# A change to a kernel

A Trainium2 kernel in raw Bass. Each change is traced through the code before it is run; then its result is given, and at the end why.

## The inputs

From the reference program:

~~~python
kernel_name = 'mk_macaron_d1_jaxref_r4_948a5a'
_drawn_inputs = setup_inputs
def setup_inputs(seed: int=0):
    np.random.seed(seed)
    _w = jnp.asarray
    def _L0_attn_setup():
        import jax, jax.numpy as jnp
        import numpy as np
        B, T, D, K = (4, 512, 512, 4)
        LN_EPS = 1e-05
        def _gated_scan(lam, z):
            b, t, d = z.shape
            k = lam.shape[0]
            a = jnp.broadcast_to(lam.astype(z.dtype), (b, t, d, k))
            zb = jnp.broadcast_to(z[..., None], (b, t, d, k))
            def combine(c1, c2):
                a1, b1 = c1
                a2, b2 = c2
                return (a1 * a2, b2 + a2 * b1)
            _, m = jax.lax.associative_scan(combine, (a, zb), axis=1)
            return m
        key = jax.random.key(seed)
        k_x, k_w = jax.random.split(key, 2)
        x = jax.random.normal(k_x, (B, T, D), dtype=jnp.float32)
        W = jax.random.normal(k_w, (D, D), dtype=jnp.float32) / np.sqrt(D)
        lam0 = jnp.asarray([0.999, 0.99, 0.9, 0.999], dtype=jnp.float32)
        lam_logit = jnp.log(lam0 / (1.0 - lam0))
        eta = jnp.asarray([1.0, 1.0, 1.0, 0.1], dtype=jnp.float32)
        gamma = jnp.ones((D,), dtype=jnp.float32)
        beta = jnp.zeros((D,), dtype=jnp.float32)
        return {'x': x, 'W': W, 'lam_logit': lam_logit, 'eta': eta, 'gamma': gamma, 'beta': beta}
    _L0_attn_in = _L0_attn_setup()
    def _L0_ffn_setup():
        import jax, jax.numpy as jnp
        import numpy as np
        DIM_IN = 512
        DIM_HIDDEN = 2048
        key = jax.random.key(seed)
        k_x, k_g, k_u, k_d = jax.random.split(key, 4)
        s_in = 1.0 / np.sqrt(DIM_IN)
        s_hid = 1.0 / np.sqrt(DIM_HIDDEN)
        x = jax.random.normal(k_x, (4, 512, DIM_IN), dtype=jnp.float32)
        w_gate = jax.random.uniform(k_g, (DIM_HIDDEN, DIM_IN), jnp.float32, -s_in, s_in)
        w_up = jax.random.uniform(k_u, (DIM_HIDDEN, DIM_IN), jnp.float32, -s_in, s_in)
        w_down = jax.random.uniform(k_d, (DIM_IN, DIM_HIDDEN), jnp.float32, -s_hid, s_hid)
        return {'x': x, 'w_gate': w_gate, 'w_up': w_up, 'w_down': w_down}
    _L0_ffn_in = _L0_ffn_setup()
    _d = {'L0_attn_x': _L0_attn_in['x'], 'L0_attn_W': _L0_attn_in['W'], 'L0_attn_lam_logit': _L0_attn_in['lam_logit'], 'L0_attn_eta': _L0_attn_in['eta'], 'L0_attn_gamma': _L0_attn_in['gamma'], 'L0_attn_beta': _L0_attn_in['beta'], 'L0_ffn_w_gate': _L0_ffn_in['w_gate'], 'L0_ffn_w_up': _L0_ffn_in['w_up'], 'L0_ffn_w_down': _L0_ffn_in['w_down']}
    _x0 = _d['L0_attn_x']
    _d['L0_attn_x'] = jax.random.normal(jax.random.fold_in(jax.random.key(seed), 1), (4, 512, 512), dtype=_x0.dtype)
    del _x0
    return _d
def setup_inputs(seed=0):
    import zlib
    import numpy as np
    out = dict(_drawn_inputs(seed))
    spreads = {'L0_attn_gamma': (1.0, 0.2), 'L0_attn_beta': (0.0, 0.1)}
    factors = {}
    for name, (base, spread) in spreads.items():
        noise = np.random.default_rng([zlib.crc32(name.encode()), seed]).standard_normal(out[name].shape)
        drawn = base * np.exp(spread * noise) if base else spread * noise
        out[name] = jnp.asarray(drawn.astype(out[name].dtype))
    for name, factor in factors.items():
        out[name] = (out[name] * factor).astype(out[name].dtype)
    return out
~~~

## The kernel

This version passes the check below. Parts that the changes do not touch are left out, as marked.

~~~python
from contextlib import ExitStack
import concourse.bass as bass
from concourse import mybir
F32 = mybir.dt.float32
F32R = mybir.dt.float32r
ALU = mybir.AluOpType
ACT = mybir.ActivationFunctionType
P = 128
# ... lines 9 to 14 stand in the diff
    K = lam_logit_in.shape[0]
    DT = D // P
    ST = tokens // P
    W = DT * P
    HALF = W // 2
    PH = 4
# ... lines 21 to 26 stand in the diff
            return ctx.enter_context(nc.sbuf_tensor(name, shape, dt))
        def sem(name):
            return ctx.enter_context(nc.semaphore(name))
        with nc.sbuf_tensor("xt_front", [P, 5, 4, tokens], F32), \
# ... lines 31 to 42 stand in the diff
        h_t = sb("h_t", [P, DT, tokens])
        gb = sb("gb", [P, 2, D])
        zw = sb("zw", [P, 2, W], F32R)
        ident = sb("ident", [P, P])
        lam = sb("lam", [P, K])
        lam_tmp = sb("lam_tmp", [P, 2, K])
# ... lines 49 to 64 left out
        dn_raw = gb
# ... lines 66 to 73 left out
            return k - 1
# ... lines 75 to 81 stand in the diff
            return ctx.enter_context(nc.psum_tensor(name, [P, 512], F32))
        ps_a, ps_b, ps_c = bank("ps_a"), bank("ps_b"), bank("ps_c")
# ... lines 84 to 89 stand in the diff
        def chain_bank(si):
            return ps_d[0] if si == 1 else ps_b if si % 2 else ps_a
        def p2_bank(si):
            return ps_d[1] if si == 1 else ps_a if si % 2 else ps_b
        def p5_bank(si):
            return ps_d[2] if si == 1 else ps_c
# ... lines 96 to 122 left out
        def sg(name):
            return tmp[:, {"11": 0, "12": 1, "21": 2, "22": 3}[name], :]
        def p1s(si):
            return hid1[:, 13 + si, :] if si < 2 else tmp[:, 4, :]
        def u2s(si):
            return tmp[:, 5 + si % 2, :]
# ... lines 129 to 134 stand in the diff
        def raw(l, half):
            return tmp[:, 4 * l + 2 * half:4 * l + 2 * half + 2, :]
        x_raw = {B11: raw(0, 0), B21: raw(0, 1), B22: raw(1, 1), T2: hid1[:, 0:2, :], T1: hid1[:, 2:4, :],
                 T3: hid1[:, 4:6, :], T4: hid1[:, 6:8, :]}
        b12 = raw(1, 0)
        def parts(k, op):
            if k == 0:
                return (T2, T3, T1, T4).index(op) + 1
            return 4 + 7 * (k - 1) + op + 1
        def first_part(r, part):
            op = 5 * (r // 4)
            return xt[:, op:op + 2, part, :, r % 4 * P:(r % 4 + 1) * P]
        def a21_part(u, part):
# ... lines 148 to 153 stand in the diff
            return hid1[:, (6 if j < 4 else 14) + k % 2, :]
        def zw_raw(j):
            return hid1[:, 12 + j % 2, :]
# ... lines 157 to 160 left out
        dn_raw_arrived = [sem(f"dn_raw_arrived{u}") for u in range(2)]
# ... lines 162 to 168 left out
        dn_stored = [sem(f"dn_stored{u}") for u in range(DN)]
        zw_stored = sem("zw_stored")
        items_stored = [sem(f"items_stored{u}") for u in range(2)]
        gua_loaded = [sem(f"gua_loaded{u}") for u in range(2)]
# ... lines 173 to 178 stand in the diff
        const_set = sem("const_set")
# ... lines 180 to 188 left out
        p1_done, p2_done, p3_done = sem("p1_done"), sem("p2_done"), sem("p3_done")
        p4_done, p5_done, p6_done, p7_done = sem("p4_done"), sem("p5_done"), sem("p6_done"), sem("p7_done")
# ... lines 191 to 196 stand in the diff
        silu_loaded = sem("silu_loaded")
# ... lines 198 to 208 left out
        xhi_ready = sem("xhi_ready")
# ... lines 210 to 215 stand in the diff
        lo0_ready = sem("lo0_ready")
        d1lo_ready = sem("d1lo_ready")
        zlo_ready = sem("zlo_ready")
        xlo_ready = sem("xlo_ready")
# ... lines 220 to 225 stand in the diff
        post_mv_done, post_ve_done = sem("post_mv_done"), sem("post_ve_done")
# ... lines 227 to 239 left out
        def wait(eng, semaphore, n):
            if n > 0:
                eng.wait_ge(semaphore, n)
        def dn_loads(n):
            return len(range(16 + (n - 16) % DN, n + 1, DN))
        block = ctx.enter_context(nc.Block())
        @block.sync
        def _(sp):
            x_v = x_in.rearrange("b (s p) d -> b p s d", p=P)
            out_v = out.rearrange("b (s p) d -> b p s d", p=P)
            def load_x_unit(r):
                sp.dma_start(x_tok[:, r, :], x_v[r // ST, :, r % ST, :]).then_inc(x_unit[r], 16)
            def load_stage(k):
# ... lines 253 to 259 left out
                elif k > 4:
                    last = 16 if k == 17 else k - 2
                    sp.wait_ge(gua_lo, made(last))
                    sp.wait_ge(gub_lo, made(last))
# ... lines 264 to 266 left out
                sp.dma_start(stage[u][:, 0:8:6, :],
                             w_ffn_in[2 * q + 1, :, base:base + W].rearrange("p (a n) -> p a n", a=2)
# ... lines 269 to 274 stand in the diff
                wait(sp, zw_lo, j - 1)
# ... lines 276 to 284 left out
            def keep_item(k, item):
# ... lines 286 to 289 left out
                sp.dma_start(gu_kept[k % SETS, :, item], gu[:, k % 2, item, :, :].bitcast(F32)
# ... lines 291 to 297 stand in the diff
            def fetch_a(g):
                sp.wait_ge(p7_done, upto(g - 2))
                sp.dma_start(gu[:, g % 2, 0:4, :, :].bitcast(F32), gu_kept[g % SETS, :, 0:4]
                             ).then_inc(gua_loaded[g % 2], 16)
            def fetch_b(g):
                sp.wait_ge(p3_done, upto(g - 2))
# ... lines 304 to 313 stand in the diff
                if j == 0:
# ... lines 315 to 326 left out
            def store_unit(b, q):
                sp.dma_start(out_v[b, :, q, :], x_tok[:, b * ST + q, :]).then_inc(out_stored, 16)
            def store_tile(b):
                sp.dma_start(out_v[b], x_tok[:, b * ST:(b + 1) * ST, :]).then_inc(out_stored, 16)
# ... lines 331 to 340 left out
            for k in range(2, SETS):
# ... lines 342 to 358 left out
                if k == 4:
                    sp.dma_start(x_tok[:, 8:12, :], x_v[2]).then_inc(x_late[0], 16)
# ... lines 361 to 363 left out
                if 6 <= k < 10:
# ... lines 365 to 376 stand in the diff
            sp.wait_ge(dn_stored[3], 16 * 4)
            fetch_dn(19)
            for n in range(16 + DN, 32 + DN):
                fetch_dn(n)
# ... lines 381 to 389 left out
            for p in range(1, PH):
                for si in range(SETS):
# ... lines 392 to 399 left out
                    if si == 1:
# ... lines 401 to 405 left out
# ... lines 406 to 417 stand in the diff
                    if p in (1, 2) and m < 0:
                        load_back(p, 0, m + 4)
                    if p in (1, 2) and 4 <= m < 8:
# ... lines 421 to 436 stand in the diff
# ... lines 437 to 439 left out
                elif si == 2:
                    act.wait_ge(t_step, 4 * p + 3)
                elif si % 2:
                    act.wait_ge(c11_done, upto(g - 1))
# ... lines 444 to 472 left out
            def silu_of(g, name):
# ... lines 474 to 483 left out
                if name == "21":
                    if q > 0:
                        act.wait_ge(lo0_ready, 16 * p + 2 * q)
                    if p == 0 and q == 1:
                        act.wait_ge(t_step, 4)
                    elif q == 0:
                        act.wait_ge(t_step, 4 * p + 4)
                        act.wait_ge(xlo_ready, parts(p, B21))
                    act.wait_ge(p4_done, upto(g))
# ... lines 493 to 500 stand in the diff
                act.wait_ge(sums_ready, made(k))
                if k < 4:
                    act.wait_ge(plain_done, 6 if k == 2 else 8)
                else:
                    act.wait_ge(p7_done, upto(k - 2))
                    act.wait_ge(gua_stored[k % 2], (k - 2) // 2 * 16)
                act.copy(gu[:, k % 2, 0:4, 0, :], stage[place(k)][:, 1:5, :]).then_inc(gua_hi, 1)
# ... lines 508 to 531 left out
            def first_silu(name):
                act.wait_ge(plain_done, {"11": 1, "21": 2, "12": 5, "22": 6}[name])
                ps = {"11": ps_a, "21": ps_b, "12": ps_c, "22": aux}[name]
                done = {"11": silu11, "21": silu21, "12": silu12, "22": silu22}[name]
                act.activation(first_sg(name), ps[:, :], ACT.Silu).then_inc(done, 1)
            def dn_hi_of(h):
# ... lines 538 to 544 stand in the diff
                act.copy(zw[:, 0, :], zw_raw(j)).then_inc(zw_hi, 1)
            def place_z_first(p, q0, q1):
                if q0 == 12:
# ... lines 548 to 550 left out
                    wait(act, zlo_ready, 8 * (p - 1))
# ... lines 552 to 591 left out
            def hi_x(k, op):
# ... lines 593 to 596 left out
                if op in (T2, T3, T1, T4):
                    act.wait_ge(t_step, 4 * k + {T1: 1, T2: 2, T3: 3, T4: 4}[op])
                if op in (T4, B22) and k > 0:
                    act.wait_ge(second_placed, 12 * k)
                if op == T4 and k == 0:
                    act.wait_ge(plain_done, 8)
# ... lines 603 to 614 stand in the diff
            for r in (1, 3, 5, 7):
                act.dma_start(x_tok[:, r, :], x_v[r // ST, :, r % ST, :]).then_inc(x_unit[r], 16)
# ... lines 617 to 671 left out
            for p in range(PH):
# ... lines 673 to 675 left out
                for si in range(2, SETS):
# ... lines 677 to 699 left out
                    if not up:
                        silu_of(g, "22")
# ... lines 702 to 707 stand in the diff
                            act.wait_ge(lam_arrived, 16)
# ... lines 709 to 716 left out
                    if beside and si == 11:
# ... lines 718 to 723 stand in the diff
                d1_hi(p, 2)
                for m in range(16):
                    if m + 3 < 16:
                        d1_hi(p, m + 3)
                    if p < PH - 1:
# ... lines 729 to 750 left out
        def _(pool):
            def sums(k):
# ... lines 753 to 755 left out
                pool.tensor_tensor(w[:, 5, :], w[:, 0, :], w[:, 6, :], ALU.add).then_inc(sum_step, 1)
                pool.tensor_tensor(w[:, 3, :], w[:, 2, :], w[:, 0, :], ALU.subtract).then_inc(sum_step, 1)
                pool.wait_ge(sum_step, 3 * (k - 2) + 1)
# ... lines 759 to 764 stand in the diff
                pool.tensor_tensor(lnx_rstd[:, r], lnx_ve[:, r], minus_half[:, 0:r.stop - r.start],
                                   ALU.pow).then_inc(lnx_rstd_done, 1)
            def place_second(k):
                pool.wait_ge(x_blocks_turned, 8 * k)
                pool.wait_ge(lo0_ready, 16 * k)
                pool.wait_ge(lnx_rstd_done, 4 * k + 4)
                for q in range(12):
                    wait(pool, second_placed, 12 * (k - 1) + q)
# ... lines 773 to 806 left out
            for k in range(2, SETS + 1):
# ... lines 808 to 813 stand in the diff
            rstd_x(1, 2)
# ... lines 815 to 839 left out
        def _(dve):
# ... lines 841 to 852 left out
            def c12(g):
                si = g % SETS
                dve.wait_ge(u2_copied, upto(g))
                dve.wait_ge(p3_done, upto(g))
                dst = u2s(si) if si % 2 else sg("12")
                dve.tensor_tensor(dst, u2s(si), p5_bank(si)[:, :], ALU.add).then_inc(c12_done, 1)
            def gated11(g):
                p, q = g // SETS, g % SETS // 2
# ... lines 861 to 867 stand in the diff
# ... lines 868 to 870 left out
                dve.tensor_tensor(hid1[:, 2 * q + 1, :], u3s(g % SETS), sg("22"), ALU.mult).then_inc(hid1_done, 1)
            def gated12(g):
                p, q = g // SETS, g % SETS // 2
                dve.wait_ge(c12_done, upto(g))
                dve.wait_ge(silu12, 8 * p + q + 1)
                dve.tensor_tensor(hid1[:, 2 * q, :], u2s(g % SETS), sg("12"), ALU.mult).then_inc(hid1_done, 1)
            def gated21(g):
# ... lines 878 to 884 stand in the diff
                dve.wait_ge(hi0_ready, 16 * p + 2 * q + odd + 1)
                v = hid0_sum(g, odd)
                dve.tensor_tensor(hid0[:, odd, 1, :], v, hid0[:, odd, 0, :].bitcast(F32), ALU.subtract
                                  ).then_inc(lo0_ready, 1)
            def gu_lo_a(k):
                dve.wait_ge(gua_hi, made(k))
                dve.tensor_tensor(gu[:, k % 2, 0:4, 1, :], stage[place(k)][:, 1:5, :],
                                  gu[:, k % 2, 0:4, 0, :].bitcast(F32), ALU.subtract).then_inc(gua_lo, 1)
# ... lines 893 to 913 left out
            def first_gated(name):
                dve.wait_ge({"11": silu11, "21": silu21, "12": silu12, "22": silu22}[name], 1)
                dve.wait_ge(plain_done, {"11": 3, "21": 4, "12": 7, "22": 8}[name])
                if name in ("12", "22"):
                    dve.wait_ge(t_step, 4)
                    dve.wait_ge(xlo_ready, parts(0, T2))
                ps = {"11": ps_d[0], "21": ps_d[1], "12": ps_d[2], "22": ps_d[3]}[name]
                dst = {"11": first_sg("11"), "21": first_sg("21"), "12": hid1[:, 0, :], "22": hid1[:, 1, :]}[name]
                done = {"11": hid11_done, "21": hid21_done, "12": hid1_done, "22": hid1_done}[name]
# ... lines 923 to 930 stand in the diff
# ... lines 931 to 1101 left out
                    stats_x(1, si - 9)
# ... lines 1103 to 1108 stand in the diff
# ... lines 1109 to 1116 left out
            def before_c12(p, si):
# ... lines 1118 to 1123 stand in the diff
                    if si == 3:
# ... lines 1125 to 1173 left out
            def one_set(p, si):
# ... lines 1175 to 1182 left out
                if up:
                    lo0(g, 0)
# ... lines 1185 to 1194 stand in the diff
                dve.wait_ge(lam_steps, 1)
                dve.reciprocal(lam[:, :], lam_tmp[:, 0, :]).then_inc(lam_steps, 1)
                dve.wait_ge(lam_steps, 2)
            def window(p):
# ... lines 1199 to 1289 left out
            for p in range(PH):
                if p > 0:
                    first_quad(p)
                for si in range(2, SETS):
# ... lines 1294 to 1300 stand in the diff
                pe.matmul(dst, a_hi, b_hi, start=start, stop=False, skip_group_check=chained)
                pe.matmul(dst, a_hi, b_lo, start=False, stop=False, skip_group_check=chained)
                return pe.matmul(dst, a_lo, b_hi, start=False, stop=stop, skip_group_check=chained)
            def six(dst, g, item, op, start):
                for k in range(2):
                    a = slice(k * P, (k + 1) * P)
                    last = three(dst[:, :], gu[:, g % 2, item, 0, a], gu[:, g % 2, item, 1, a],
# ... lines 1308 to 1376 left out
            def prod3(g):
                operand(g, B22)
                pe.wait_ge(c22_done, upto(g))
                six(p5_bank(g % SETS), g, S4, B22, False).then_inc(p3_done, 1)
            def down_ready(n):
                if n < HT:
                    pe.wait_ge(dn_lo, n + 1)
                else:
                    pe.wait_ge(dn_loaded[n % DN], 16 * dn_loads(n))
# ... lines 1386 to 1393 stand in the diff
                if h == 0:
                    pe.wait_ge(hid21_done, 8 * p + 1)
                    if p == 0:
                        pe.wait_ge(hid11_done, 1)
                    else:
                        pe.wait_ge(c11_done, upto(16 * p + 1))
                down0(p, h, 0)
                down0(p, h, 1)
            def down0_end(p, h):
                if h == 0:
                    if p == 0:
                        pe.wait_ge(hid1_done, 2)
                    else:
                        pe.wait_ge(c12_done, upto(16 * p + 1))
                down0(p, h, 2)
                down0(p, h, 3).then_inc(d_done, 1)
            def down1(p, m):
# ... lines 1411 to 1414 left out
                for q in range(ST):
                    if m == 0:
                        if q == 0:
                            pe.wait_ge(c11_done, upto(16 * p + 15))
                        if q == 1:
                            pe.wait_ge(hid21_done, 8 * p + 8)
                        if q == 2:
                            pe.wait_ge(c12_done, upto(16 * p + 15))
# ... lines 1423 to 1433 stand in the diff
            def plain_part(dst, u, row, col, w_part, x_part, c=slice(0, tokens)):
                for j in range(2):
                    w = a21_part(u, w_part) if row == 1 and j == 0 else gu[:, u, (A11, A12, None, A22)[2 * row + j],
                                                                           w_part, :]
                    x = xt[:, 5 * col + j, x_part, :, :]
                    for k in range(2):
                        last = pe.matmul(dst[:, c], w[:, k * P:(k + 1) * P], x[:, k, c],
# ... lines 1441 to 1443 left out
            def plain_first():
# ... lines 1445 to 1452 left out
                for h, c in enumerate(halves):
                    pe.wait_ge(first_lo, 2 * h + 2)
                    last = plain_part(ps_a, 0, 0, 0, 0, 1, c)
# ... lines 1456 to 1466 left out
            def turn_x(r):
# ... lines 1468 to 1479 left out
                ps, row = turn_bank(r), row_x(0, r)
                for c in range(DT):
                    last = pe.transpose(ps[:, c * P:(c + 1) * P], row[:, c * P:(c + 1) * P], ident[:, :])
                last.then_inc(turned_x, 1)
            def mix(p, s):
# ... lines 1485 to 1492 left out
                for k in range(DT):
                    last = three(by_tile(aux), zx[:, 0, k, a], zx[:, 1, k, a], zw_chunk(p, k, 0),
# ... lines 1495 to 1548 left out
            for p in range(PH):
                if p > 0:
                    first_quad(p)
                for si in range(2, SETS):
                    g = SETS * p + si
                    prod1(g)
# ... lines 1555 to 1572 stand in the diff
    from concourse.bass_utils import run_bass_kernel_spmd
# ... lines 1574 to 1598 left out
~~~

## The check

Each version is built for the chip and then run in the instruction-level simulator with its race detector on. The run must end, and the outputs must be finite and agree with the reference within bounds. A version can fail by a data race, a semaphore race, a deadlock, NaN or inf, wrong values, a read of memory that it has not written, or a refusal by the build. The simulator fills memory that was never written with NaN and refuses most reads of bytes that still belong to an earlier tile. The race detector takes semaphore waits and drains, with what follows from them, as order. Queue order serves between TensorE's matmuls and transposes, except in the row-tile case below; on another engine it does not order a compute instruction's write after an earlier compute instruction's read, whatever the distance. It also counts as data races, when nothing orders them, two engines on one PSUM bank and 32-partition quadrant, reads included; two matmuls from different row tiles of one tiling mode into one bank and quadrant; and two Pool instructions in which different Q7 cores both read or both write the same 16 partitions, the cores being counted from each operand's start partition. A wait on an engine's compute instruction covers its earlier compute instructions. Most reads of SBUF or PSUM bytes last written under another tensor's name are refused, padding included.

## Change 1, to the kernel above

~~~diff
--- before.py
+++ after.py
@@ -9,6 +9,7 @@
 EPS = 1e-5
 S2, A11, S3, A12, S1, A22, S4 = range(7)
 B11, B21, T2, T3, T1, T4, B22 = range(7)
+Q5, Q6, Q3, Q7, Q4 = range(5)
 def macaron_kernel(nc, x_in, w_ffn_in, w_scan_in, lam_logit_in, eta_in, gamma_in, beta_in, out):
     tiles, tokens, D = x_in.shape
     HT = w_ffn_in.shape[0]
@@ -21,6 +22,10 @@
     SETS = 16
     WARM = 18
     DN = 4
+    PAIRS = HT // 2
+    LAST = PH - 1
+    SEG = 32 * LAST
+    STAGES = (B11, B21, T2, T3, T1, T4, B22)
     assert tokens == 512 and D == 512 and DT == ST == 4 and HT == 16 and tiles == 4 and K == 4
     with ExitStack() as ctx:
         def sb(name, shape, dt=F32):
@@ -31,12 +36,14 @@
                 nc.sbuf_tensor("x_turn", [P, 2 * ST, tokens], F32) as x_turn:
             pass
         xt = sb("xt", [P, 7, 2, 2, tokens], F32R)
+        with nc.sbuf_tensor("zx_rows", [P, 2 * DT, tokens], F32) as zx_rows:
+            pass
         zx = sb("zx", [P, 2, DT, tokens], F32R)
         hid1 = sb("hid1", [P, HT, tokens])
         hid0 = sb("hid0", [P, 2, 2, tokens], F32R)
         tmp = sb("tmp", [P, 8, tokens])
         gu = sb("gu", [P, 2, 7, 2, HALF], F32R)
-        dn = sb("dn", [P, DN, 2, D], F32R)
+        dn = sb("dn", [P, DN, 2, 2, HALF], F32R)
         with nc.sbuf_tensor("zw_rows", [P, tiles * ST, D], F32R) as zw_rows:
             pass
         x_tok = sb("x_tok", [P, tiles * ST, D])
@@ -75,7 +82,8 @@
         def upto(g):
             return g - 1
         gu_kept = nc.dram_tensor("gu_kept", [SETS, P, 7, 2, HALF], F32).ap()
-        dn_kept = nc.dram_tensor("dn_kept", [HT, P, 2, D], F32).ap()
+        dn_kept = nc.dram_tensor("dn_kept", [HT, P, 2, 2, HALF], F32).ap()
+        t_kept = nc.dram_tensor("t_kept", [PAIRS, P, 4, 2, HALF], F32).ap()
         zw_kept = nc.dram_tensor("zw_kept", [DT, P, 2, W], F32).ap()
         x_kept = nc.dram_tensor("x_kept", [2 * ST, P, D], F32).ap()
         def bank(name):
@@ -84,6 +92,7 @@
         ps_d = [bank(f"ps_d{q}") for q in range(ST)]
         aux = bank("aux")
         d1_ps = [ps_a, ps_b, ps_c, aux]
+        x_ps, y_ps, z_ps = [ps_d[0], ps_d[1]], [ps_d[2], ps_d[3]], [aux, ps_a]
         first_turn_ps = [ps_d[0], ps_d[1], ps_d[2], ps_d[3], ps_a, ps_b, ps_d[2], ps_d[3]]
         def by_tile(ps):
             return ps[:, :].rearrange("p (c n) -> p c n", c=DT)
@@ -129,6 +138,8 @@
         def u3s(si):
             return hid1[:, 15, :] if si == 1 else tmp[:, 7, :]
         def hid0_sum(g, odd):
+            if g >= SETS * LAST:
+                return first_row(g % SETS // 2, odd)
             if g < 2:
                 return first_sg("21") if odd else first_sg("11")
             return sg("21") if odd else p1s(g % SETS)
@@ -148,6 +159,27 @@
             return zx[:, part, 2, u * HALF:(u + 1) * HALF]
         def first_sg(name):
             return hid1[:, {"11": 8, "21": 9, "12": 10, "22": 11}[name], :]
+        def by_half(row):
+            return row.rearrange("p (a n) -> p a n", a=2)
+        def t_raw(j):
+            r = 4 * (j % 2)
+            return zx_rows[:, r:r + 2, :].rearrange("p r (a n) -> p (r a) n", a=2)
+        def t_part(part):
+            return zx[:, part, 2:4, :].rearrange("p r (a n) -> p (r a) n", a=2)
+        def first_rows(i, odd):
+            if i == 0:
+                return h_t[:, 2 * odd:2 * odd + 2, :]
+            if i == 1:
+                return zw[:, :, :].bitcast(F32) if odd else gb[:, :, :]
+            r = 4 * odd + 2 * (i - 2)
+            return x_tok[:, r:r + 2, :]
+        def first_row(q, odd):
+            return first_rows(q // 2, odd)[:, q % 2, :]
+        def stage_rows(w, i):
+            return {Q5: hid1[:, 4 * i:4 * i + 3:2, :], Q6: zx_rows[:, 2 * i:2 * i + 2, :], Q3: first_rows(i, 1),
+                    Q7: first_rows(i, 0), Q4: hid1[:, 4 * i + 1:4 * i + 4:2, :]}[w]
+        def stage_op(n):
+            return STAGES[n % len(STAGES)]
         def row_x(k, r):
             return hid1[:, 8 + r if k == 0 else r % 2, :]
         def scan_row(j, k):
@@ -173,6 +205,7 @@
         gub_loaded = [sem(f"gub_loaded{u}") for u in range(2)]
         dn_loaded = [sem(f"dn_loaded{u}") for u in range(DN)]
         zw_loaded = sem("zw_loaded")
+        t_stored = sem("t_stored")
         x_stored = sem("x_stored")
         x_back = [sem(f"x_back{b}") for b in range(2)]
         out_stored = sem("out_stored")
@@ -191,6 +224,9 @@
         plain_done = sem("plain_done")
         d_done = sem("d_done")
         d1_last = sem("d1_last")
+        first_done = sem("first_done")
+        batch_done = sem("batch_done")
+        bank_done = sem("bank_done")
         turned_x = sem("turned_x")
         z_done = sem("z_done")
         exp_done = sem("exp_done")
@@ -210,6 +246,9 @@
         gua_hi, gub_hi = sem("gua_hi"), sem("gub_hi")
         dn_hi = sem("dn_hi")
         zw_hi = sem("zw_hi")
+        t_hi = sem("t_hi")
+        stage_hi = sem("stage_hi")
+        t_sums = sem("t_sums")
         lam_steps = sem("lam_steps")
         c11_done, c22_done, c12_done = sem("c11_done"), sem("c22_done"), sem("c12_done")
         hid11_done, hid21_done, hid1_done = sem("hid11_done"), sem("hid21_done"), sem("hid1_done")
@@ -220,6 +259,10 @@
         gua_lo, gub_lo = sem("gua_lo"), sem("gub_lo")
         dn_lo = sem("dn_lo")
         zw_lo = sem("zw_lo")
+        t_lo = sem("t_lo")
+        s_step = sem("s_step")
+        stage_lo = sem("stage_lo")
+        block_added = sem("block_added")
         y0_added, y1_added = sem("y0_added"), sem("y1_added")
         lnx_mv_done, lnx_ve_done = sem("lnx_mv_done"), sem("lnx_ve_done")
         lnz_mv_done, lnz_ve_done = sem("lnz_mv_done"), sem("lnz_ve_done")
@@ -269,6 +312,7 @@
                              ).then_inc(odd_arrived[u], 16)
             def load_dn_raw(h):
                 wait(sp, dn_lo, h - 1)
+                wait(sp, t_sums, 4 * (h // 2))
                 sp.dma_start(dn_raw[:, h % 2, :], w_ffn_in[h, :, 2 * W:2 * W + D]
                              ).then_inc(dn_raw_arrived[h % 2], 16)
             def load_zw_raw(j):
@@ -291,7 +335,11 @@
                              ).then_inc(items_stored[k % 2], 16)
             def keep_dn(h):
                 sp.wait_ge(dn_lo, h + 1)
-                sp.dma_start(dn_kept[h], dn[:, h % DN, :, :].bitcast(F32)).then_inc(dn_stored[h % DN], 16)
+                sp.dma_start(dn_kept[h], dn[:, h % DN, :, :, :].bitcast(F32)).then_inc(dn_stored[h % DN], 16)
+            def keep_t(j):
+                sp.wait_ge(t_lo, j + 1)
+                for part in range(2):
+                    sp.dma_start(t_kept[j, :, :, part], t_part(part).bitcast(F32)).then_inc(t_stored, 16)
             def keep_zw(j):
                 sp.wait_ge(zw_lo, j + 1)
                 sp.dma_start(zw_kept[j], zw[:, :, :].bitcast(F32)).then_inc(zw_stored, 16)
@@ -304,10 +352,27 @@
                 sp.dma_start(gu[:, g % 2, 4:7, :, :].bitcast(F32), gu_kept[g % SETS, :, 4:7]
                              ).then_inc(gub_loaded[g % 2], 16)
             def fetch_dn(n):
-                if n >= 32 * PH:
-                    return
-                sp.wait_ge(d_done, n - DN + 1)
-                sp.dma_start(dn[:, n % DN, :, :].bitcast(F32), dn_kept[n % HT]).then_inc(dn_loaded[n % DN], 16)
+                if n < SEG + DN:
+                    sp.wait_ge(d_done, n - DN + 1)
+                elif n < SEG + PAIRS + DN:
+                    sp.wait_ge(first_done, 2 * (n - SEG - DN + 1))
+                else:
+                    sp.wait_ge(batch_done, n - SEG - PAIRS - DN + 1)
+                if n < SEG:
+                    kept = dn_kept[n % HT]
+                elif n < SEG + PAIRS:
+                    q = n - SEG
+                    kept = dn_kept[2 * q:2 * q + 2, :, 0].rearrange("h p t n -> p h t n")
+                else:
+                    w, i = divmod(n - SEG - PAIRS, 4)
+                    if n == SEG + PAIRS:
+                        sp.wait_ge(t_stored, 32 * PAIRS)
+                    if w == Q3:
+                        kept = dn_kept[4 * i + 1:4 * i + 4:2, :, 1].rearrange("h p t n -> p h t n")
+                    else:
+                        c = {Q5: 0, Q7: 1, Q6: 2, Q4: 3}[w]
+                        kept = t_kept[2 * i:2 * i + 2, :, c].rearrange("j p t n -> p j t n")
+                sp.dma_start(dn[:, n % DN, :, :, :].bitcast(F32), kept).then_inc(dn_loaded[n % DN], 16)
             def fetch_zw(p, j):
                 if j == 0 and p == 1:
                     sp.wait_ge(zw_stored, 16 * DT)
@@ -365,12 +430,16 @@
                     keep_zw(k - 6)
                     if k < 8:
                         load_zw_raw(k - 4)
+                if k >= 4 and k % 2 == 0:
+                    keep_t(k // 2 - 2)
+            keep_t(6)
             sp.wait_ge(dn_stored[0], 16 * 4)
             fetch_dn(16)
             sp.dma_start(x_tok[:, 12:16, :], x_v[3]).then_inc(x_late[1], 16)
             sp.wait_ge(dn_stored[1], 16 * 4)
             fetch_dn(17)
             keep_dn(15)
+            keep_t(7)
             sp.wait_ge(dn_stored[2], 16 * 4)
             fetch_dn(18)
             load_stage(17)
@@ -406,12 +475,17 @@
                         continue
                     if g + 2 < SETS * PH:
                         fetch_a(g + 2)
-                    fetch_dn(32 * p + si - 2 + DN)
+                    if p < LAST:
+                        fetch_dn(32 * p + si - 2 + DN)
+                    elif si > 2 and si % 2:
+                        fetch_dn(SEG + si // 2 - 1 + DN)
                     if g + 2 < SETS * PH:
                         fetch_b(g + 2)
                     if beside and si == 15:
                         load_back(p, 0, 0)
                         load_back(p, 0, 1)
+                if p == LAST:
+                    break
                 for n in range(32 * p + 14, 32 * p + 32):
                     fetch_dn(n + DN)
                     m = n - 32 * p - 16
@@ -421,16 +495,23 @@
                         load_back(p, 1, m - 4)
                     if p == 1 and 8 <= m < 12:
                         keep_x(m - 4)
-                    if p == 2 and m in (8, 10, 12, 14) or p == 3 and m in (4, 6, 8, 10):
+                    if p == 2 and m in (8, 10, 12, 14):
                         sp.wait_ge(y0_added, 4 * p + 4)
-                        store_unit(2 * (p - 2), (m - (8 if p == 2 else 4)) // 2)
+                        store_unit(0, (m - 8) // 2)
                 if p == 2:
                     sp.wait_ge(y1_added, 4 * p + 4)
                     store_tile(1)
-            for q in range(ST):
-                sp.wait_ge(y1_added, 4 * (PH - 1) + q + 1)
-                sp.dma_start(out_v[3, :, q, :], x_tok[:, 3 * ST + q, :]).then_inc(out_stored, 16)
-            sp.wait_ge(out_stored, 16 * 13)
+            for n in range(SEG + PAIRS + DN - 1, SEG + PAIRS + 20):
+                fetch_dn(n)
+            sp.wait_ge(block_added, 10)
+            store_tile(2)
+            sp.wait_ge(block_added, 12)
+            sp.dma_start(out_v[3, :, :, HALF:D], x_tok[:, 12:16, HALF:D]).then_inc(out_stored, 16)
+            for b in range(2):
+                sp.wait_ge(block_added, 13 + b)
+                sp.dma_start(out_v[3, :, 2 * b:2 * b + 2, 0:HALF], x_tok[:, 12 + 2 * b:14 + 2 * b, 0:HALF]
+                             ).then_inc(out_stored, 16)
+            sp.wait_ge(out_stored, 16 * 9)
         @block.scalar
         def _(act):
             def copy_p1(g):
@@ -493,8 +574,11 @@
                     act.activation(sg("21"), chain_bank(g % SETS)[:, :], ACT.Silu).then_inc(silu21, 1)
             def hi0(g, odd):
                 p, q = g // SETS, g % SETS // 2
-                n = 32 * p + 2 * (q - 1) + odd if q else 32 * (p - 1) + 14 + odd
-                wait(act, d_done, n + 1)
+                if p == LAST and q:
+                    act.wait_ge(first_done, 2 * (q - 1) + odd + 1)
+                else:
+                    n = 32 * p + 2 * (q - 1) + odd if q else 32 * (p - 1) + 14 + odd
+                    wait(act, d_done, n + 1)
                 act.wait_ge(hid21_done if odd else hid11_done, 8 * p + q + 1)
                 act.copy(hid0[:, odd, 0, :], hid0_sum(g, odd)).then_inc(hi0_ready, 1)
             def gu_hi_a(k):
@@ -538,7 +622,13 @@
                 act.wait_ge(dn_raw_arrived[h % 2], 16 * (h // 2 + 1))
                 wait(act, d_done, h - DN + 1)
                 wait(act, dn_stored[h % DN], 16 * (h // DN))
-                act.copy(dn[:, h % DN, 0, :], dn_raw[:, h % 2, :]).then_inc(dn_hi, 1)
+                act.copy(dn[:, h % DN, :, 0, :], by_half(dn_raw[:, h % 2, :])).then_inc(dn_hi, 1)
+            def t_hi_of(j):
+                act.wait_ge(t_sums, 4 * j + 4)
+                if j == 0:
+                    act.wait_ge(plain_done, 8)
+                wait(act, t_stored, 32 * j)
+                act.copy(t_part(0), t_raw(j)).then_inc(t_hi, 1)
             def zw_hi_of(j):
                 act.wait_ge(zw_raw_arrived[j % 2], 16 * (j // 2 + 1))
                 wait(act, zw_stored, 16 * j)
@@ -603,12 +693,24 @@
                 act.copy(xt[:, op, 0, :, :], x_raw[op]).then_inc(xhi_ready, 1)
             def d1_hi(p, m):
                 wait(act, d_done, 32 * p + 16 + m - 4 + 1 if m >= 4 else 32 * p)
-                if m < 4 and p == 0:
-                    act.wait_ge(plain_done, 8)
+                if m < 2 and p == 0:
+                    act.wait_ge(t_lo, PAIRS)
+                if 2 <= m < 4 and p == 0:
+                    act.wait_ge(t_stored, 32 * PAIRS)
                 if m < 4 and p in (1, 2):
                     act.wait_ge(z_done, 8 * p)
                 act.wait_ge(hid1_done, 16 * p + 2 * (m // 2) + 2)
                 act.copy(zx[:, 0, m % 4, :], hid1[:, m, :]).then_inc(d1hi_ready, 1)
+            def stage_hi_of(n):
+                w, i = divmod(n, 4)
+                if n < len(STAGES):
+                    done = {B11: p1_done, B21: p2_done, T2: p6_done, T3: p7_done, T1: p5_done, T4: p4_done,
+                            B22: p3_done}[stage_op(n)]
+                    act.wait_ge(done, upto(SETS * PH - 1))
+                else:
+                    act.wait_ge(batch_done, n - len(STAGES) + 1)
+                act.wait_ge(s_step, 4 * (2 * i + 1) + (2 if w == Q5 else 4))
+                act.copy(xt[:, stage_op(n), 0, :, :], stage_rows(w, i)).then_inc(stage_hi, 1)
             def load_silu():
                 act.activation(post_ve[:, :], minus_half[:, 0:2], ACT.Silu).then_inc(silu_loaded, 1)
             x_v = x_in.rearrange("b (s p) d -> b p s d", p=P)
@@ -702,6 +804,10 @@
                         silu_of(g, "21")
                     if p == 0:
                         dn_hi_of(si)
+                        if si % 2 == 0:
+                            t_hi_of(si // 2 - 1)
+                        if si == 15:
+                            t_hi_of(7)
                         if 5 <= si < 9:
                             zw_hi_of(si - 5)
                         if si == 11:
@@ -718,6 +824,12 @@
                         for j in (4, 5, 6):
                             hi_total(p, j)
                 g = SETS * p + SETS - 1
+                if p == LAST:
+                    stage_hi_of(0)
+                    hi0(g, 1)
+                    for n in range(1, 20):
+                        stage_hi_of(n)
+                    break
                 d1_hi(p, 0)
                 hi0(g, 1)
                 d1_hi(p, 1)
@@ -759,6 +871,19 @@
                 pool.tensor_tensor(w[:, 1, :], w[:, 5, :], w[:, 2, :], ALU.subtract).then_inc(sum_step, 1)
                 pool.wait_ge(sum_step, 3 * (k - 2) + 3)
                 pool.tensor_tensor(w[:, 7, :], w[:, 4, :], w[:, 1, :], ALU.subtract).then_inc(sums_ready, 1)
+            def t_sums_of(j):
+                even, odd = dn_raw[:, 0, :], dn_raw[:, 1, :]
+                b11, b12, b21, b22 = even[:, 0:HALF], even[:, HALF:D], odd[:, 0:HALF], odd[:, HALF:D]
+                t = t_raw(j)
+                pool.wait_ge(dn_raw_arrived[0], 16 * (j + 1))
+                pool.wait_ge(dn_raw_arrived[1], 16 * (j + 1))
+                wait(pool, t_lo, j - 1)
+                pool.tensor_tensor(t[:, 0, :], b12, b11, ALU.subtract).then_inc(t_sums, 1)
+                pool.tensor_tensor(t[:, 1, :], b22, b12, ALU.subtract).then_inc(t_sums, 1)
+                pool.wait_ge(t_sums, 4 * j + 1)
+                pool.tensor_tensor(t[:, 2, :], b22, t[:, 0, :], ALU.subtract).then_inc(t_sums, 1)
+                pool.wait_ge(t_sums, 4 * j + 3)
+                pool.tensor_tensor(t[:, 3, :], b21, t[:, 2, :], ALU.subtract).then_inc(t_sums, 1)
             def rstd_x(k, c):
                 pool.wait_ge(lnx_ve_done, 4 * k + c + 1)
                 r = units_of(k, c)
@@ -808,6 +933,8 @@
                 if k == 4:
                     pool.wait_ge(xlo_ready, parts(0, T4))
                 sums(k)
+                if k % 2 == 0 and k <= SETS:
+                    t_sums_of(k // 2 - 1)
                 if k == 11:
                     rstd_x(1, 0)
                     rstd_x(1, 1)
@@ -861,7 +988,9 @@
                 v = p1s(g % SETS)
                 dve.wait_ge(c11_done, upto(g))
                 dve.wait_ge(silu11, 8 * p + q + 1)
-                dve.tensor_tensor(v, v, sg("11"), ALU.mult).then_inc(hid11_done, 1)
+                if p == LAST and q == PAIRS // 2:
+                    dve.wait_ge(out_stored, 16 * 5)
+                dve.tensor_tensor(hid0_sum(g, 0), v, sg("11"), ALU.mult).then_inc(hid11_done, 1)
             def gated22(g):
                 p, q = g // SETS, g % SETS // 2
                 dve.wait_ge(c22_done, upto(g))
@@ -878,7 +1007,7 @@
                 p, q = g // SETS, g % SETS // 2
                 dve.wait_ge(silu21, 8 * p + q + 1)
                 dve.wait_ge(p4_done, upto(g))
-                dve.tensor_tensor(sg("21"), sg("21"), chain_bank(g % SETS)[:, :], ALU.mult
+                dve.tensor_tensor(hid0_sum(g, 1), sg("21"), chain_bank(g % SETS)[:, :], ALU.mult
                                   ).then_inc(hid21_done, 1)
             def lo0(g, odd):
                 p, q = g // SETS, g % SETS // 2
@@ -923,8 +1052,38 @@
                 dve.tensor_tensor(dst, first_sg(name), ps[:, :], ALU.mult).then_inc(done, 1)
             def dn_lo_of(h):
                 dve.wait_ge(dn_hi, h + 1)
-                dve.tensor_tensor(dn[:, h % DN, 1, :], dn_raw[:, h % 2, :], dn[:, h % DN, 0, :].bitcast(F32),
-                                  ALU.subtract).then_inc(dn_lo, 1)
+                dve.tensor_tensor(dn[:, h % DN, :, 1, :], by_half(dn_raw[:, h % 2, :]),
+                                  dn[:, h % DN, :, 0, :].bitcast(F32), ALU.subtract).then_inc(dn_lo, 1)
+            def t_lo_of(j):
+                dve.wait_ge(t_hi, j + 1)
+                dve.tensor_tensor(t_part(1), t_raw(j), t_part(0).bitcast(F32), ALU.subtract).then_inc(t_lo, 1)
+            def s_of(q):
+                tile1_even, tile1_odd = hid1[:, 2 * q, :], hid1[:, 2 * q + 1, :]
+                s3, s4, s2 = first_row(q, 0), first_row(q, 1), zx_rows[:, q, :]
+                dve.wait_ge(hid1_done, 16 * LAST + 2 * q + 2)
+                dve.wait_ge(lo0_ready, 16 * LAST + 2 * q + 2)
+                dve.tensor_tensor(s3, first_row(q, 0), tile1_even, ALU.subtract).then_inc(s_step, 1)
+                dve.tensor_tensor(tile1_even, tile1_even, tile1_odd, ALU.add).then_inc(s_step, 1)
+                dve.wait_ge(s_step, 4 * q + 1)
+                dve.tensor_tensor(s2, tile1_odd, s3, ALU.subtract).then_inc(s_step, 1)
+                dve.wait_ge(s_step, 4 * q + 3)
+                dve.tensor_tensor(s4, first_row(q, 1), s2, ALU.subtract).then_inc(s_step, 1)
+            def stage_lo_of(n):
+                w, i = divmod(n, 4)
+                dve.wait_ge(stage_hi, n + 1)
+                dve.tensor_tensor(xt[:, stage_op(n), 1, :, :], stage_rows(w, i),
+                                  xt[:, stage_op(n), 0, :, :].bitcast(F32), ALU.subtract).then_inc(stage_lo, 1)
+            def add_block(banks, b, tile, half, semaphore, n, added=0):
+                dve.wait_ge(semaphore, n)
+                wait(dve, block_added, added)
+                x = x_tok[:, 4 * tile + 2 * b:4 * tile + 2 * b + 2, half * HALF:(half + 1) * HALF]
+                dve.scalar_tensor_tensor(x, by_half(banks[b][:, :]), 0.5, x, ALU.mult, ALU.add
+                                         ).then_inc(block_added, 1)
+            def add_product(w):
+                banks, tile, half, added = {Q5: (z_ps, 3, 1, 0), Q6: (x_ps, 2, 1, 0), Q3: (z_ps, 2, 1, 8),
+                                            Q7: (x_ps, 3, 1, 6), Q4: (x_ps, 3, 0, 0)}[w]
+                add_block(banks, 0, tile, half, bank_done, w + 1, added)
+                add_block(banks, 1, tile, half, batch_done, 4 * w + 4, added)
             def zw_lo_of(j):
                 dve.wait_ge(zw_hi, j + 1)
                 dve.tensor_tensor(zw[:, 1, :], zw_raw(j), zw[:, 0, :].bitcast(F32), ALU.subtract
@@ -1103,6 +1262,8 @@
             def after_c11(p, si):
                 if p == 0:
                     gu_lo_a(si + 1)
+                if p == LAST and si % 2 == 0:
+                    s_of(si // 2 - 1)
                 if p in (1, 2):
                     if si in (2, 3, 6):
                         scan_begin(p, {2: 0, 3: 1, 6: 3}[si])
@@ -1118,6 +1279,10 @@
                 if p == 0:
                     gu_lo_b(si + 1)
                     dn_lo_of(si)
+                    if si % 2 == 0:
+                        t_lo_of(si // 2 - 1)
+                    if si == 15:
+                        t_lo_of(7)
                     if 5 <= si < 9:
                         zw_lo_of(si - 5)
                 if p in (1, 2):
@@ -1185,10 +1350,14 @@
                     gated22(g)
                     gated21(g)
                 before_c12(p, si)
+                if p == LAST and si == SETS - 1:
+                    lo0(g, 1)
+                    stage_lo_of(0)
                 c12(g)
                 if up:
                     gated12(g)
-                    lo0(g, 1)
+                    if p < LAST or si < SETS - 1:
+                        lo0(g, 1)
             def decays():
                 dve.wait_ge(exp_done, 1)
                 dve.tensor_scalar(lam_tmp[:, 0, :], lam_tmp[:, 1, :], 1.0, None, ALU.add).then_inc(lam_steps, 1)
@@ -1294,7 +1463,22 @@
                     one_set(p, si)
                     if p == 0 and si == 13:
                         decays()
-                window(p)
+                if p < LAST:
+                    window(p)
+            stage_lo_of(1)
+            s_of(PAIRS - 1)
+            stage_lo_of(2)
+            for b in range(2):
+                add_block(x_ps, b, 2, 0, first_done, 2 * PAIRS - 1)
+            stage_lo_of(3)
+            for b in range(2):
+                add_block(y_ps, b, 2, 0, first_done, 2 * PAIRS, b + 1)
+            stage_lo_of(4)
+            for n in range(5, 20):
+                stage_lo_of(n)
+                if n % 4 == 1:
+                    add_product(n // 4 - 1)
+            add_product(Q4)
         @block.tensor
         def _(pe):
             def three(dst, a_hi, a_lo, b_hi, b_lo, start, stop, chained=False):
@@ -1386,8 +1570,8 @@
             def down0(p, h, q):
                 a = slice(q * P, (q + 1) * P)
                 s = (32 * p + h) % DN
-                return three(ps_d[q][:, :], hid0[:, h % 2, 0, a], hid0[:, h % 2, 1, a], dn[:, s, 0, :],
-                             dn[:, s, 1, :], h == 0, h == HT - 1)
+                return three(by_half(ps_d[q][:, :]), hid0[:, h % 2, 0, a], hid0[:, h % 2, 1, a], dn[:, s, :, 0, :],
+                             dn[:, s, :, 1, :], h == 0, h == HT - 1)
             def down0_begin(p, h):
                 down_ready(32 * p + h)
                 pe.wait_ge(lo0_ready, 16 * p + h + 1)
@@ -1423,11 +1607,51 @@
                         if q == 3 and p in (1, 2):
                             pe.wait_ge(h_free, 8 * p)
                     a = slice(q * P, (q + 1) * P)
-                    last = three(d1_ps[q][:, :], zx[:, 0, m % 4, a], zx[:, 1, m % 4, a], dn[:, s, 0, :],
-                                 dn[:, s, 1, :], m == 0, m == HT - 1)
+                    last = three(by_half(d1_ps[q][:, :]), zx[:, 0, m % 4, a], zx[:, 1, m % 4, a], dn[:, s, :, 0, :],
+                                 dn[:, s, :, 1, :], m == 0, m == HT - 1)
                     if m == HT - 1 and q < ST - 1:
                         last.then_inc(d1_last, 1)
                 last.then_inc(d_done, 1)
+            def unit_half(banks, t):
+                return banks[t // 2][:, t % 2 * HALF:(t % 2 + 1) * HALF]
+            def first_block(q, odd):
+                n = SEG + q
+                if odd == 0:
+                    pe.wait_ge(dn_loaded[n % DN], 16 * dn_loads(n))
+                pe.wait_ge(lo0_ready, 16 * LAST + 2 * q + odd + 1)
+                if q == 0 and odd == 0:
+                    pe.wait_ge(hid21_done, 8 * LAST + 1)
+                    pe.wait_ge(c11_done, upto(SETS * LAST + 1))
+                if q == 0 and odd == 1:
+                    pe.wait_ge(c12_done, upto(SETS * LAST + 1))
+                for t in range(ST):
+                    a = slice(t * P, (t + 1) * P)
+                    last = three(unit_half(y_ps if odd else x_ps, t), hid0[:, odd, 0, a], hid0[:, odd, 1, a],
+                                 dn[:, n % DN, odd, 0, :], dn[:, n % DN, odd, 1, :], q == 0 and t % 2 == 0,
+                                 q == PAIRS - 1, True)
+                last.then_inc(first_done, 1)
+            def batch(w, i):
+                m = 4 * w + i
+                n = SEG + PAIRS + m
+                banks = z_ps if w in (Q5, Q3) else x_ps
+                pe.wait_ge(dn_loaded[n % DN], 16 * dn_loads(n))
+                pe.wait_ge(stage_lo, m + 1)
+                if i == 0 and w == Q5:
+                    pe.wait_ge(y1_added, 4 * LAST)
+                    pe.wait_ge(c11_done, upto(SETS * PH - 1))
+                if i == 0 and w != Q5:
+                    pe.wait_ge(block_added, {Q6: 2, Q3: 6, Q7: 8, Q4: 12}[w])
+                op = stage_op(m)
+                for b in range(2):
+                    for k in range(2):
+                        for t in (2 * b, 2 * b + 1):
+                            a = slice(t * P, (t + 1) * P)
+                            last = three(unit_half(banks, t), xt[:, op, 0, k, a], xt[:, op, 1, k, a],
+                                         dn[:, n % DN, k, 0, :], dn[:, n % DN, k, 1, :],
+                                         w == Q5 and i == k == 0 and t % 2 == 0, i == 3 and k == 1, True)
+                    if b == 0 and i == 3:
+                        last.then_inc(bank_done, 1)
+                last.then_inc(batch_done, 1)
             def keep_warm(n):
                 for _ in range(n):
                     pe.matmul(ps_b[:, 0:P], ident[:, :], ident[:, :], start=True, stop=True)
@@ -1555,18 +1779,29 @@
                     prod2(g)
                     beside_set(p, si, "p2")
                     prod6(g)
-                    down0_begin(p, si - 2)
+                    if p < LAST:
+                        down0_begin(p, si - 2)
+                    else:
+                        first_block((si - 2) // 2, si % 2)
                     prod7(g)
                     prod5(g)
                     prod4(g)
                     beside_set(p, si, "p4")
-                    down0_end(p, si - 2)
+                    if p < LAST:
+                        down0_end(p, si - 2)
                     prod3(g)
+                if p == LAST:
+                    break
                 for h in (14, 15):
                     down0_begin(p, h)
                     down0_end(p, h)
                 for m in range(HT):
                     down1(p, m)
+            for odd in range(2):
+                first_block(PAIRS - 1, odd)
+            for w in (Q5, Q6, Q3, Q7, Q4):
+                for i in range(4):
+                    batch(w, i)
 def kernel(**inputs):
     import numpy as np
     import concourse.bacc as bacc
~~~

### Trace

1. Inventory, in diff order.
- Constants: `PAIRS` = 8, `LAST` = 3, `SEG` = 96, and `STAGES`, seven `xt` operand slots.
- Memory: `zx_rows` shares the bytes of `zx`; `dn` becomes `[P, DN, 2, 2, HALF]`; DRAM gains `t_kept`; `x_ps`, `y_ps`, `z_ps` pair existing banks.
- Helpers: `hid0_sum` points to `first_row` in phase 3; `t_raw`, `t_part`, `first_rows`, `stage_rows`.
- Semaphores: `t_stored`, `first_done`, `batch_done`, `bank_done`, `t_hi`, `stage_hi`, `t_sums`, `t_lo`, `s_step`, `stage_lo`, `block_added`.
- SP: `load_dn_raw` gains a wait; `keep_t`; `fetch_dn` gets three regimes; the final stores change.
- ACT: `hi0`, `dn_hi_of`, `t_hi_of`, `d1_hi`, `stage_hi_of`, and the phase 3 tail.
- Pool: `t_sums_of`.
- DVE: new destinations in `gated11` and `gated21`; `dn_lo_of`, `t_lo_of`, `s_of`, `stage_lo_of`, `add_block`, `add_product`; `lo0` moved in the last set.
- PE: `down0` and `down1` through `by_half`; `first_block`, `batch`.

2. Size of `dn`: 4·2·2·256 elements equals 4·2·512. `zx_rows` is released before `zx` is allocated. SBUF does not grow.

3. Phase 0 sharing of `zx`. `t_raw(j)` holds rows 0-1 or 4-5, `t_part` rows 2-3 and 6-7. `a21_part` reads rows 2 and 6; `t_hi_of(0)` waits for `plain_done` 8. Does `d1_hi` overwrite anything still live? For m of 0 and 1 it waits for `t_lo` 8, the last reader of the raw rows; for m of 2 and 3 it waits for `t_stored` 256, which is 8 pairs with two DMAs each. Those waits keep the rows.

4. `t_sums_of` on Pool. t[0] is written (4j+1), t[1] (4j+2), then the wait for 4j+1 precedes t[2], and the wait for 4j+3 precedes t[3]. No instruction writes an operand of an earlier one within a pair. Across pairs, j+2 reuses the rows, and `wait(pool, t_lo, j - 1)`, with j replaced by j+2, asks for j+1, so pair j has been read by DVE. `load_dn_raw(2)` waits for `t_sums` 4, after both raw slots were read. Where that load stands on SP is partly left out.

5. `fetch_dn`. For n = 96..99 it waits for `d_done` 93..96, and phase 2 ends at 96. For n = 100 it waits for `first_done` 2, for n = 107 for 16. For n = 108 it waits for `batch_done` 1. The in-loop calls at odd `si` from 3 to 15 give n = 100..106; the tail starts at 96+8+4-1 = 107 and ends at 123. Every index from 100 to 123 is fetched once.

6. Phase 3 rows. `gated11` writes `first_row(q, 0)`: `h_t` for q 0-1, `gb` for 2-3, `x_tok` rows 0-3 for 4-7. `x_tok` rows 0-7 must be stored first; `dve.wait_ge(out_stored, 16 * 5)` covers four units of tile 0 and tile 1. `hi0`, `lo0` and `s_of` read the same names. Earlier uses of `h_t` in phase 2 are in left-out lines.

7. `s_of(q)`, first trip q = 0 at `after_c11(3, 2)`. Waits: `hid1_done` 50 and `lo0_ready` 50. The second wait covers DVE's own reading of `first_row` in `lo0`, so writing s3 in place is ordered after that. Then:
`dve.tensor_tensor(s3, first_row(q, 0), tile1_even, ALU.subtract).then_inc(s_step, 1)`
`dve.tensor_tensor(tile1_even, tile1_even, tile1_odd, ALU.add).then_inc(s_step, 1)`
`dve.wait_ge(s_step, 4 * q + 1)`.
The first reads `hid1[:, 0, :]`; the second writes it. Does anything order that write after that read? No wait stands between the two: the wait for `s_step` 4q+1 follows the write. The check does not take queue order on DVE as order for a write after an earlier read. The waits before the first instruction concern older producers and cannot cover it.

8. Can an implicit order rescue it? The Trainium skill's VectorE page calls DRAIN a start-to-start gap, not a visibility fence, and the race detector counts explicit semaphore waits and drains. No drain instruction is printed here. The pair repeats for q = 1, a middle q = 4 (`hid1` row 8) and q = 7 (row 14), with the same missing order each time. This is a data race on the printed lines.

9. The rest of `s_of`: s2 reads s3 after 4q+1; s4 reads s2 after 4q+3. Both reads after writes are covered. s4 overwrites `first_row(q, 1)`, last read by `lo0` and ACT's `hi0`, whose count `lo0_ready` 48+2q+2 implies.

10. Stages. `stage_hi_of(0)` reads `hid1` rows 0 and 2 after `s_step` 6, which is the sum instruction for q = 1. Slot B11 is free after `p1_done` of set 63. For n = 7 slot B11 is reused after `batch_done` 1. The low part follows `stage_hi`, so its reader is finished too.

11. Deadlock at the end of set 63. ACT does `stage_hi_of(0)` and then `hi0(63, 1)`; DVE does `lo0(63, 1)`, then `stage_lo_of(0)`, then `c12`. `stage_hi_of(0)` needs `p1_done` and an `s_step` long past. `hi0` needs `first_done` 14, which is `first_block(6, 1)` in set 63, whose own `lo0_ready` 62 comes from pair 6. Nothing there needs `c12(63)`. `first_block(7, ·)` comes after the loop. No cycle appears.

12. PSUM. `first_block` starts a bank only at q = 0 and t even; the t odd half finds cleared bits and overwrites, as the PSUM page of the Trainium skill describes for groups in one bank. In `batch`, Q5 starts `z_ps` the same way; Q6, Q3, Q7 and Q4 accumulate. `block_added` runs 2, 4, 6, 8, 10, 12, 14 over x, y, Q5, Q6, Q3, Q7, Q4; PE waits 2, 6, 8, 12, each being the last read of its pair of banks. Adds of bank 0 run while PE writes bank 1, a different bank. The repeated adds into one `x_tok` block wait for counts 1, 2, 6 and 8, each covering the earlier one. Stores need 10, 12, 13, 14, and the final count is 5 + 4 = 9.

13. Weighing. Counts, slots and banks close. The unordered overwrite of `tile1_even` in `s_of` is met on every schedule once phase 3 is reached, and nothing found fails earlier. Values in the simulator would come out right, since DVE runs in order, but the detector is forecast to report a data race on `hid1`. The remaining doubt lies in the left-out lines and in whether the detector treats this adjacent pair as stated.

Verdict before the run: it fails with a data race (chance of passing: 17 in 100).

### Result

The version passed the check. It also gave the right result on a Trainium2 chip.

## Why change 1 passed

A near version failed with a data race:

~~~text
RaceCondition: Single-core race (core 0)
READ(x_tok) without proper synchronization with prior op WRITE(x_tok) which is DVE instruction #1033, but this READ is only synchronized with DVE instructions through #1030.
Prior Instruction I-5454 : DVE TensorScalarPtr wait:S[first_done]>=15 out=[dt.float32@x_tok_set+4096:[[8192, 128], [512, 2], [1, 256]]] in=[dt.float32@ps_d0_set:[[512, 128], [1, 512]], 0.5, dt.float32@x_tok_set+4096:[[8192, 128], [512, 2], [1, 256]]] op0=AluOpType.mult reverse0=False op1=AluOpType.add reverse1=False apply_transpose=False is_tensor_scalar_addr=False is_scalar_tensor_tensor=True is_tensor_tensor_scan=False negate_second_output=False  update:S[block_added]++1
[cut]
~~~

From that version to this one:

~~~diff
--- before.py
+++ after.py
@@ -1074,14 +1074,15 @@
                 dve.tensor_tensor(xt[:, stage_op(n), 1, :, :], stage_rows(w, i),
                                   xt[:, stage_op(n), 0, :, :].bitcast(F32), ALU.subtract).then_inc(stage_lo, 1)
-            def add_block(banks, b, tile, half, semaphore, n):
+            def add_block(banks, b, tile, half, semaphore, n, added=0):
                 dve.wait_ge(semaphore, n)
+                wait(dve, block_added, added)
                 x = x_tok[:, 4 * tile + 2 * b:4 * tile + 2 * b + 2, half * HALF:(half + 1) * HALF]
                 dve.scalar_tensor_tensor(x, by_half(banks[b][:, :]), 0.5, x, ALU.mult, ALU.add
                                          ).then_inc(block_added, 1)
             def add_product(w):
-                banks, tile, half = {Q5: (z_ps, 3, 1), Q6: (x_ps, 2, 1), Q3: (z_ps, 2, 1), Q7: (x_ps, 3, 1),
-                                     Q4: (x_ps, 3, 0)}[w]
-                add_block(banks, 0, tile, half, bank_done, w + 1)
-                add_block(banks, 1, tile, half, batch_done, 4 * w + 4)
+                banks, tile, half, added = {Q5: (z_ps, 3, 1, 0), Q6: (x_ps, 2, 1, 0), Q3: (z_ps, 2, 1, 8),
+                                            Q7: (x_ps, 3, 1, 6), Q4: (x_ps, 3, 0, 0)}[w]
+                add_block(banks, 0, tile, half, bank_done, w + 1, added)
+                add_block(banks, 1, tile, half, batch_done, 4 * w + 4, added)
             def zw_lo_of(j):
                 dve.wait_ge(zw_hi, j + 1)
@@ -1472,5 +1473,5 @@
             stage_lo_of(3)
             for b in range(2):
-                add_block(y_ps, b, 2, 0, first_done, 2 * PAIRS)
+                add_block(y_ps, b, 2, 0, first_done, 2 * PAIRS, b + 1)
             stage_lo_of(4)
             for n in range(5, 20):
~~~

The place most easily broken is the repeated adds into `x_tok`. `add_block` reads `x`, adds 0.5 times a bank and writes `x` back, and six blocks get a second add. `wait(dve, block_added, added)` keeps each second read behind the first write: the two `y_ps` adds wait for 1 and 2, Q7 for 6 (Q5's adds are 5 and 6), Q3 for 8 (Q6's are 7 and 8).

The near version lacks that wait. Its message names the prior write, the add that waits `S[first_done]>=15`, which is `2 * PAIRS - 1`, at offset 4096, row 8 of `x_tok`: tile 2, `b` 0, half 0. The cut message does not name the reader; likely it is the `y_ps` add on the same block. A wait on `first_done` 16 orders DVE after PE, not after DVE's own write. That the check wants a wait there comes from the message; the VectorE page likewise says DRAIN does not make a same-engine read after write safe.

In `s_of` the overwrite of `tile1_even` directly follows a read of it on DVE with no wait. The stated check covers that pair, yet the run reported nothing. The printed text does not explain this.

The trace in hindsight. Step 7 is right as far as the printed lines go; step 8 went wrong by making a certain race of it: "This is a data race on the printed lines." The read of `tile1_even` and its overwrite are quoted rightly and no wait stands between them, so the stated check supported the suspicion; the run does not. Step 8 rested the pair on DRAIN being no visibility fence. The page's measurements there concern a read after a write, while this pair is a write after a read, and the second instruction also reads `tile1_even` itself. That difference was printed and went unweighed, though it does not by itself prove the pair ordered.

Step 12 reached the real risk: "The repeated adds into one `x_tok` block wait for counts 1, 2, 6 and 8, each covering the earlier one." Its counts recount correctly, as do 14 adds and 9 stores. It did not quote `wait(dve, block_added, added)`, and step 13 ranked the other pair above it. Step 6 does not list the odd rows that `gated21` writes (`h_t` rows 2 and 3, `zw`, `x_tok` rows 4 to 7), without harm.

To carry over. When a change adds several read-modify-write instructions to one block on VectorE, check that the waits or drains before each later one cover the earlier VectorE write itself, since a wait on the producer of the other operand need not cover it.
